# Stage-2 attention: two PSUM banks for the relative-value chunks, and a new order of work within each step on TensorE and ScalarE

A Trainium2 kernel in raw Bass, reviewed for correctness before it was run.

## The reference

~~~python
import numpy as np
import jax
import jax.numpy as jnp
def _softmax(x, axis=-1):
    return jax.nn.softmax(x, axis=axis)
def _gelu(x):
    return jax.nn.gelu(x, approximate=True)
def _silu(x):
    return jax.nn.silu(x)
def _sigmoid(x):
    return jax.nn.sigmoid(x)
def _layernorm(x, axis=-1, eps=1e-05):
    m = jnp.mean(x, axis=axis, keepdims=True)
    v = jnp.var(x, axis=axis, keepdims=True)
    return (x - m) / jnp.sqrt(v + eps)
def _scatter_add(tgt, idx, src, axis=0):
    return tgt.at[idx].add(src)
def _segment_sum(src, seg, n):
    return jax.ops.segment_sum(src, seg, n)
kernel_name = 'mk_lm_tower_d1_tok_ids1024_r4_8da2a8'
def setup_inputs(seed: int=0):
    np.random.seed(seed)
    _w = jnp.asarray
    def _rec_inputs():
        import jax
        import jax.numpy as jnp
        _rk = jax.random.key(seed)
        x = jax.random.randint(jax.random.fold_in(_rk, 1), (16, 256), 0, 12564, jnp.int32)
        return x
    x = _rec_inputs()
    def _L0_tok_setup():
        import jax, jax.numpy as jnp
        import numpy as np
        NUM_EMB = 50257
        EMB_DIM = 256
        RANK = 8
        LORA_ALPHA = 8
        SCALING = LORA_ALPHA / RANK ** 0.5
        key = jax.random.key(seed)
        k1, k2, k3, k4 = jax.random.split(key, 4)
        x = jax.random.randint(k1, (8, 1024), 0, NUM_EMB, dtype=jnp.int64)
        weight = jax.random.normal(k2, (NUM_EMB, EMB_DIM), dtype=jnp.float32)
        bound = float(np.sqrt(3.0) * np.sqrt(2.0 / 6.0) / np.sqrt(RANK))
        lora_A = jax.random.uniform(k3, (NUM_EMB, RANK), dtype=jnp.float32, minval=-bound, maxval=bound)
        lora_B = jax.random.normal(k4, (RANK, EMB_DIM), dtype=jnp.float32) * 0.02
        return {'x': x, 'weight': weight, 'lora_A': lora_A, 'lora_B': lora_B}
    _L0_tok_all = _L0_tok_setup()
    _L0_tok_in = {k: v for k, v in _L0_tok_all.items() if k in ('weight', 'lora_A', 'lora_B')}
    del _L0_tok_all
    def _L0_attn_setup():
        import math
        import jax, jax.numpy as jnp
        import numpy as np
        B, T, C, H = (8, 256, 256, 16)
        HD = C // H
        key = jax.random.key(seed)
        ks = jax.random.split(key, 7)
        return {'x': jax.random.normal(ks[0], (B, T, C), dtype=jnp.float32), 'Wattn': jax.random.normal(ks[1], (C, 3 * C), dtype=jnp.float32) * 0.02, 'battn': jax.random.normal(ks[2], (3 * C,), dtype=jnp.float32) * 0.02, 'Wproj': jax.random.normal(ks[3], (C, C), dtype=jnp.float32) * 0.02, 'bproj': jax.random.normal(ks[4], (C,), dtype=jnp.float32) * 0.02, 'embk': jax.random.normal(ks[5], (T, HD), dtype=jnp.float32) * 0.02, 'embv': jax.random.normal(ks[6], (T, HD), dtype=jnp.float32) * 0.02}
    _L0_attn_all = _L0_attn_setup()
    _L0_attn_in = {k: v for k, v in _L0_attn_all.items() if k in ('Wattn', 'battn', 'Wproj', 'bproj', 'embk', 'embv')}
    del _L0_attn_all
    def _L0_ffn_setup():
        import jax, jax.numpy as jnp
        import numpy as np
        DIM = 256
        DEPTH = 7
        PAR = 8
        N_NODES = 2 ** (DEPTH + 1) - 1
        WIDTH = PAR * N_NODES
        key = jax.random.key(seed)
        k1, k2, k3, k4 = jax.random.split(key, 4)
        init_k = float(np.sqrt(1.0 / DIM))
        init_k2 = float(np.sqrt(1.0 / ((DEPTH + 1) * PAR)))
        oldx = jax.random.normal(k1, (4, 512, DIM), dtype=jnp.float32)
        W_in = jax.random.uniform(k2, (WIDTH, DIM), jnp.float32, -init_k, init_k)
        b_in = jax.random.uniform(k3, (WIDTH,), jnp.float32, -init_k, init_k)
        W_out = jax.random.uniform(k4, (DIM, WIDTH), jnp.float32, -init_k2, init_k2)
        return {'oldx': oldx, 'W_in': W_in, 'b_in': b_in, 'W_out': W_out}
    _L0_ffn_all = _L0_ffn_setup()
    _L0_ffn_in = {k: v for k, v in _L0_ffn_all.items() if k in ('W_in', 'b_in', 'W_out')}
    del _L0_ffn_all
    return {'x': x, 'L0_tok_weight': _L0_tok_in['weight'], 'L0_tok_lora_A': _L0_tok_in['lora_A'], 'L0_tok_lora_B': _L0_tok_in['lora_B'], 'L0_attn_Wattn': _L0_attn_in['Wattn'], 'L0_attn_battn': _L0_attn_in['battn'], 'L0_attn_Wproj': _L0_attn_in['Wproj'], 'L0_attn_bproj': _L0_attn_in['bproj'], 'L0_attn_embk': _L0_attn_in['embk'], 'L0_attn_embv': _L0_attn_in['embv'], 'L0_ffn_W_in': _L0_ffn_in['W_in'], 'L0_ffn_b_in': _L0_ffn_in['b_in'], 'L0_ffn_W_out': _L0_ffn_in['W_out']}
def reference(x, L0_tok_weight, L0_tok_lora_A, L0_tok_lora_B, L0_attn_Wattn, L0_attn_battn, L0_attn_Wproj, L0_attn_bproj, L0_attn_embk, L0_attn_embv, L0_ffn_W_in, L0_ffn_b_in, L0_ffn_W_out):
    import jax
    import jax.numpy as jnp
    def _L0_tok_ref(x, weight, lora_A, lora_B):
        import jax, jax.numpy as jnp
        import numpy as np
        NUM_EMB = 50257
        EMB_DIM = 256
        RANK = 8
        LORA_ALPHA = 8
        SCALING = LORA_ALPHA / RANK ** 0.5
        base_out = weight[x]
        lora_out = jnp.einsum('bsr,rd->bsd', lora_A[x], lora_B)
        return base_out + lora_out * SCALING
    def _L0_attn_ref(x, Wattn, battn, Wproj, bproj, embk, embv):
        import math
        import jax, jax.numpy as jnp
        import numpy as np
        B, T, C, H = (8, 256, 256, 16)
        HD = C // H
        b, t, c = x.shape
        qkv = x @ Wattn + battn
        q, k, v = jnp.split(qkv, 3, axis=-1)
        q = q.reshape(b, t, H, HD).transpose(0, 2, 1, 3)
        k = k.reshape(b, t, H, HD).transpose(0, 2, 1, 3)
        v = v.reshape(b, t, H, HD).transpose(0, 2, 1, 3)
        idx = jnp.arange(t)
        rel = jnp.tril(idx[:, None] - idx[None, :])
        rk = embk[rel]
        rv = embv[rel]
        scale = 1.0 / math.sqrt(HD)
        att1 = jnp.einsum('bhtd,bhsd->bhts', q, k) * scale
        att2 = jnp.einsum('bhtd,tsd->bhts', q, rk)
        att = att1 + att2
        causal = idx[None, :] <= idx[:, None]
        att = jnp.where(causal[None, None], att, -jnp.inf)
        att = jax.nn.softmax(att, axis=-1)
        y1 = jnp.einsum('bhts,bhsd->bhtd', att, v)
        y2 = jnp.einsum('bhts,tsd->bhtd', att, rv)
        y = (y1 + y2).transpose(0, 2, 1, 3).reshape(b, t, c)
        return y @ Wproj + bproj
    def _L0_ffn_ref(oldx, W_in, b_in, W_out):
        import jax, jax.numpy as jnp
        import numpy as np
        DIM = 256
        DEPTH = 7
        PAR = 8
        N_NODES = 2 ** (DEPTH + 1) - 1
        WIDTH = PAR * N_NODES
        x = oldx.reshape(-1, DIM)
        B = x.shape[0]
        logits = x @ W_in.T + b_in
        decisions = (logits > 0).astype(jnp.int32).reshape(B, PAR, N_NODES)
        acts = jax.nn.silu(logits).reshape(B, PAR, N_NODES)
        current = jnp.zeros((B, PAR), dtype=jnp.int32)
        dmap = jax.nn.one_hot(current, N_NODES, dtype=acts.dtype)
        for d in range(DEPTH):
            cur_platform = 2 ** d - 1
            next_platform = 2 ** (d + 1) - 1
            moves = jnp.take_along_axis(decisions, current[..., None], axis=2)[..., 0]
            current = (current - cur_platform) * 2 + moves + next_platform
            dmap = dmap + jax.nn.one_hot(current, N_NODES, dtype=acts.dtype)
        masked = acts * jax.lax.stop_gradient(dmap)
        out = masked.reshape(B, WIDTH) @ W_out.T
        return out.reshape(oldx.shape)
    h = _L0_tok_ref(x, L0_tok_weight, L0_tok_lora_A, L0_tok_lora_B)
    h = h + _L0_attn_ref(_layernorm(h, axis=-1), L0_attn_Wattn, L0_attn_battn, L0_attn_Wproj, L0_attn_bproj, L0_attn_embk, L0_attn_embv)
    h = h + _L0_ffn_ref(_layernorm(h, axis=-1), L0_ffn_W_in, L0_ffn_b_in, L0_ffn_W_out)
    return h
_drawn_inputs = setup_inputs
def setup_inputs(seed=0):
    import zlib
    import numpy as np
    out = dict(_drawn_inputs(seed))
    spreads = {}
    factors = {'L0_attn_embk': 36.657, 'L0_attn_embv': 8.0, 'L0_attn_battn': 2.667}
    for name, (base, spread) in spreads.items():
        noise = np.random.default_rng([zlib.crc32(name.encode()), seed]).standard_normal(out[name].shape)
        drawn = base * np.exp(spread * noise) if base else spread * noise
        out[name] = jnp.asarray(drawn.astype(out[name].dtype))
    for name, factor in factors.items():
        out[name] = (out[name] * factor).astype(out[name].dtype)
    return out
~~~

## The kernel before

This version passed the check below.

Parts that the change does not touch are left out, as marked.

~~~python
import math
import numpy as np
import concourse.bass as bass
from concourse import mybir
from contextlib import ExitStack
F32 = mybir.dt.float32
BF16 = mybir.dt.bfloat16
F32R = mybir.dt.float32r
U32 = mybir.dt.uint32
ALU = mybir.AluOpType
ACT = mybir.ActivationFunctionType
AX = mybir.AxisListType
P = 128
BATCH, T, C, H = 16, 256, 256, 16
HD = C // H
TOK = BATCH * T
G = 8
GT = TOK // G
TILES = GT // P
GB = GT // T
BH = GB * H
CM = C // P
RANK = 8
LORA_SCALE = 8 / math.sqrt(RANK)
QK_SCALE = 1 / math.sqrt(HD)
EPS = 1e-5
PAR, DEPTH = 8, 7
WT = 2 * PAR
Q_PARTS = (0, 0, 1, 1, 0, 2)
K_PARTS = (0, 1, 0, 1, 2, 0)
KS = len(Q_PARTS) * HD
MASK = -1e30
SPAN = T + P
BLOCK = 8
JC = 16
QT = T // 4
def need(eng, sem, count):
    if not (isinstance(count, int) and count <= 0):
        eng.wait_ge(sem, count)
def apart(eng, waits_done):
    eng.sem_inc(waits_done, 1)
def first(g):
    return isinstance(g, int) and g == 0
def groups(eng, prologue, body, epilogue):
    prologue()
# ... lines 46 to 50 left out
def tower_kernel(nc, idx, tok_w, lora_a, lora_b, wattn, battn, vbias, wproj, bproj, embk_rev, embv_pad,
                 w_in, b_in, w_out, ident_in, tree_in, thr_in, out):
    ctx = ExitStack()
    with ctx:
        def sb(name, shape, dt=F32):
            return ctx.enter_context(nc.sbuf_tensor(name, shape, dt))
        def sem(name):
            return ctx.enter_context(nc.semaphore(name))
        def two(name):
            return [sem(f"{name}{n}") for n in range(2)]
        h_d = nc.dram_tensor("h_d", (TOK, C), F32, kind="Internal").ap()
        h2_d = nc.dram_tensor("h2_d", (TOK, C), F32, kind="Internal").ap()
        v_d = nc.dram_tensor("v_d", (TOK, C), F32, kind="Internal").ap()
        qk_d = nc.dram_tensor("qk_d", (2, 3, C, TOK), BF16, kind="Internal").ap()
        y1_d = nc.dram_tensor("y1_d", (C, TOK), F32, kind="Internal").ap()
        y2_d = nc.dram_tensor("y2_d", (C, TOK), F32, kind="Internal").ap()
        ps = ctx.enter_context(nc.psum_tensor("ps", [P, 8, 512], F32))
# ... lines 68 to 74 left out
        CONSTS = 16 * 5
# ... lines 76 to 80 left out
        def sb1(name, shape, dt=F32):
            return stage1.enter_context(nc.sbuf_tensor(name, shape, dt))
# ... lines 83 to 108 left out
        LN_LINKS = 7
# ... lines 110 to 136 left out
        def sb2(name, shape, dt=F32):
            return stage2.enter_context(nc.sbuf_tensor(name, shape, dt))
# ... lines 139 to 142 left out
        r_stack = sb2("r_stack", [KS + 1, SPAN], BF16)
        ekp = sb2("ekp", [HD, 3, T], BF16)
        rv = sb2("rv", [P, T, HD])
        wp = sb2("wp", [P, CM, C])
        bp = sb2("bp", [P, C])
# ... lines 148 to 152 left out
        y2s = sb2("y2s", [P, BH, QT])
        ek = y1s[0:HD, 0, :].rearrange("d (n t) -> d n t", n=2)
        y1c = sb2("y1c", [P, CM, GT])
        y2c = sb2("y2c", [P, CM, GT])
# ... lines 157 to 162 left out
        k_loaded, h_loaded = sem("k_loaded"), sem("h_loaded")
        att2_full, att2_copied, att1_full, scores_ready = (sem(n) for n in ("att2_full", "att2_copied", "att1_full", "scores_ready"))
        st_full, maxes, max_ready, exp_done, pt_full = (sem(n) for n in ("st_full", "maxes", "max_ready", "exp_done", "pt_full"))
        pt_copied = two("pt_copied")
        y1_full, y1_copied, y1_stored, y2_full, y2_copied, y2_stored = (sem(n) for n in ("y1_full", "y1_copied", "y1_stored", "y2_full", "y2_copied", "y2_stored"))
        yc_loaded, y_summed, inv_ready = sem("yc_loaded"), sem("y_summed"), sem("inv_ready")
        y_back, yn_ready, yt_full, yt_copied, proj_full, proj_ready, h2_ready, h2_stored = (
            sem(n) for n in ("y_back", "yn_ready", "yt_full", "yt_copied", "proj_full", "proj_ready", "h2_ready", "h2_stored"))
        A_USES = SPAN // JC
        STEPS = BH + 6
        A_AT = {}
        for n in range(A_USES):
            A_AT.setdefault(16 + n * (STEPS - 17) // A_USES, []).append(n)
        BACK_AT, YT_PE_AT, YT_AT, PROJ_AT = (24, 26), (28, 30), (29, 31), (32, 34)
        stage2.close()
        stage3 = ExitStack()
        def sb3(name, shape, dt=F32):
            return stage3.enter_context(nc.sbuf_tensor(name, shape, dt))
# ... lines 181 to 213 left out
        def _(sp):
# ... lines 215 to 238 left out
            def stack(which, dst, part_of, g, loaded):
                for n, part in enumerate(part_of):
                    src = qk_d[which, part, :, bass.ds(g * GT, GT)].rearrange("(h d) t -> d h t", d=HD)
                    sp.dma_start(dst[n * HD:(n + 1) * HD, :, :].rearrange("d (h b) t -> d h (b t)", h=H), src).then_inc(loaded, 16)
            def load_q(g, par):
                need(sp, y1_full, 4 * (g - 1))
# ... lines 245 to 249 left out
            def last1(g, half, par):
# ... lines 251 to 256 left out
                for n, part in enumerate(K_PARTS):
                    sp.dma_start(r_stack[n * HD:(n + 1) * HD, 0:T], ekp[:, part, :]).then_inc(ek_stacked, 16)
                store_qkv(g, half, par)
            sp.dma_start(ek[:, 0, :], embk_rev).then_inc(ek_loaded, 16)
            sp.dma_start(rv[:], bass.AP(embv_pad.tensor, 0, [[HD, P], [HD, T], [1, HD]])).then_inc(w2_loaded, 16)
            sp.dma_start(wp[:], wproj.rearrange("(m p) n -> p m n", p=P)).then_inc(w2_loaded, 16)
            sp.dma_start(bp[:], bproj.to_broadcast([P, C])).then_inc(w2_loaded, 16)
# ... lines 264 to 268 left out
            def tail(g):
                sp.wait_ge(y1_copied, 4 * (g + 1))
                apart(sp, sp_waited)
                for q in range(4):
                    dst = y1_d.rearrange("(a q d) t -> q d a t", q=4, d=HD)[q][:, :, bass.ds(g * GT, GT)]
                    sp.dma_start(dst, y1s[32 * q:32 * q + HD, :, :]).then_inc(y1_stored, 16)
                sp.wait_ge(y2_copied, 4 * (g + 1))
                apart(sp, sp_waited)
                for q in range(4):
                    for b in range(GB):
                        dst = y2_d.rearrange("(h d) t -> d h t", d=HD)[:, :, bass.ds(g * GT + b * T + q * QT, QT)]
                        src = y2s[32 * q:32 * q + HD, :, :].rearrange("p (h b) t -> p b h t", b=GB)[:, b]
                        sp.dma_start(dst, src).then_inc(y2_stored, 16)
                sp.wait_ge(y1_stored, 64 * (g + 1))
# ... lines 283 to 365 left out
        def _(act):
# ... lines 367 to 373 left out
            def back1(g, u0, u1):
                for u in range(u0, u1):
                    act.wait_ge(qk_full, 4 * g + u + 1)
                    need(act, qk_part3, 4 * g + u - 1)
                    need(act, parts_stored[u % 2], 16 * (2 * g + u // 2))
                    bias = small[:, u:u + 1] if u < 2 else small[:, 4 + u:5 + u]
                    for dst in (x32[u % 2][:], parts[u % 2][:, 0, :]):
                        ins = nc.scalar.activation(dst, ps[:, 5 + u % 2, :], ACT.Identity, bias=bias,
                                                   scale=1.0 if u < 2 else QK_SCALE)
                    ins.then_inc(qk_copied, 1)
            def body1(g, half, par):
                back1(g, 0, 2)
                front1(g + 1, half, 1 - par)
                back1(g, 2, 4)
            act.wait_ge(consts, CONSTS)
            act.wait_ge(kb_ready, 1)
            groups(act, lambda: front1(0, 0, 0), body1, lambda g, half, par: back1(g, 0, 4))
            act.wait_ge(stage1_done, 1)
            def copy_att2(g, half, par, n):
                if n == 0:
                    need(act, y2_full, 4 * (g - 1))
                act.wait_ge(att2_full, A_USES * g + n + 1)
                nc.scalar.activation(att[par][:, :, n * JC:(n + 1) * JC],
                                     ps[:, 1, :].rearrange("p (j x) -> p x j", x=BH), ACT.Copy).then_inc(att2_copied, 1)
            def exps(g, half, par, x):
                act.wait_ge(max_ready, BH * g + x + 1)
                need(act, pt_full, BH * g + x - 1)
                sc, pr = ps[:, 2 + x % 2, :], probs[x % 2]
                h, b = x // GB, x % GB
                nc.scalar.activation(pr[:, 0:P], sc[:, 0:P], ACT.Exp, bias=neg_max[:, x, 0:1],
                                     accum_out=sums[par][:, h, b, 0:1])
                nc.scalar.activation(pr[:, P:SPAN], sc[:, P:SPAN], ACT.Exp, bias=neg_max[:, x, 1:2],
                                     accum_out=sums[par][:, h, b, 1:2]).then_inc(exp_done, 1)
            def copy_pt(g, half, par, x):
                act.wait_ge(pt_full, BH * g + x + 1)
                nc.scalar.activation(att[par][:, x, :], ps[:, 4 + x % 2, 0:SPAN], ACT.Copy).then_inc(pt_copied[0], 1)
            def copy_y1(g, nb):
                act.wait_ge(y1_full, 4 * g + nb + 1)
                need(act, y1_stored, 64 * g)
                nc.scalar.activation(y1s[:, nb, :], ps[:, 6, :], ACT.Copy).then_inc(y1_copied, 1)
            def tail_yt(g, m):
                act.wait_ge(yt_full, 2 * g + m + 1)
                nc.scalar.activation(yt[:, m, :], ps[:, 7, :], ACT.Copy).then_inc(yt_copied, 1)
            def attention(g, half, par, following):
                for s in range(STEPS):
                    if 0 <= s - 2 < BH:
                        exps(g, half, par, s - 2)
                    if 0 <= s - 3 < BH // 2:
                        copy_pt(g, half, par, s - 3)
                    if s >= 13 and (s - 13) % BLOCK == 0:
                        copy_y1(g, (s - 13) // BLOCK)
                    if following:
                        for n in A_AT.get(s, ()):
                            copy_att2(g + 1, half + par, 1 - par, n)
                    if not first(g) and s in YT_AT:
                        tail_yt(g - 1, YT_AT.index(s))
            def first2():
                for n in range(A_USES):
                    copy_att2(0, 0, 0, n)
            def last2(g, half, par):
                attention(g, half, par, False)
                act.wait_ge(w3_loaded, 32)
                act.wait_ge(att1_full, BH * G)
                for p in range(PAR):
                    cols = slice(2 * P * p, 2 * P * (p + 1))
                    nc.scalar.activation(wi_hi[:, :, cols], wi[:, :, cols], ACT.Copy)
                    nc.scalar.activation(wo_hi[:, 2 * p:2 * p + 2, :], wo[:, 2 * p:2 * p + 2, :], ACT.Copy).then_inc(w_hi, 1)
                tail_yt(g, 0)
                tail_yt(g, 1)
            groups(act, first2, lambda g, half, par: attention(g, half, par, True), last2)
            def root3(g):
                act.wait_ge(var3, g + 1)
                nc.scalar.activation(ln3[:, 1, :], ln3[:, 0, :], ACT.Sqrt).then_inc(std3, 1)
            def copy_x3(g, par):
                act.wait_ge(x3_transposed, g + 1)
                nc.scalar.activation(x_hi[par][:], ps[:, 0:2, :], ACT.Copy).then_inc(x_rounded, 1)
            def silus(g, p):
                for m in range(2):
                    if m == 0:
                        act.wait_ge(dec_ready, PAR * g + p + 1)
                    else:
                        act.wait_ge(logit_full, WT * g + 2 * p + 2)
                    need(act, masked_ready, WT * g + 2 * (p - 2) + m + 1)
                    nc.scalar.activation(acts[p % 2][m][:], ps[:, 2 + m, :], ACT.Silu,
                                         bias=small[:, 8 + 2 * p + m:9 + 2 * p + m]).then_inc(acts_ready, 1)
            def high(g, p):
                for m in range(2):
                    act.wait_ge(masked_ready, WT * g + 2 * p + m + 1)
                    need(act, ffn_full, PAR * g + p - 1)
                    nc.scalar.activation(m_hi[p % 2][m][:], masked[p % 2][m][:], ACT.Copy).then_inc(hi_ready, 1)
            def first3():
                root3(0)
                copy_x3(0, 0)
            def trees(g, half, par, following):
                for p in range(PAR + 1):
                    if p < PAR:
                        silus(g, p)
                    if p >= 1:
                        high(g, p - 1)
                    if p == 3 and following:
                        root3(g + 1)
                    if p == 6 and following:
                        copy_x3(g + 1, 1 - par)
            groups(act, first3, lambda g, half, par: trees(g, half, par, True),
                   lambda g, half, par: trees(g, half, par, False))
        @block.vector
        def _(dve):
# ... lines 481 to 506 left out
                for u in range(u0, u1):
                    dve.wait_ge(qk_copied, 4 * g + u + 1)
                    nc.vector.tensor_tensor(rest[u % 2][:], x32[u % 2][:], parts[u % 2][:, 0, :], ALU.subtract).then_inc(qk_rest, 1)
                    dve.wait_ge(qk_rest, 4 * g + u + 1)
                    nc.vector.tensor_copy(parts[u % 2][:, 1, :], rest[u % 2][:]).then_inc(qk_part2, 1)
                    dve.wait_ge(qk_part2, 4 * g + u + 1)
                    nc.vector.tensor_tensor(parts[u % 2][:, 2, :], rest[u % 2][:], parts[u % 2][:, 1, :], ALU.subtract).then_inc(qk_part3, 1)
            def back1_v(g, half, par):
                for m in range(2):
                    dve.wait_ge(v_full, 2 * g + m + 1)
                    nc.vector.tensor_tensor(v_out[par][:, 2 * m:2 * m + 2, :], ps[:, 7, :].rearrange("p (i c) -> p i c", i=2),
                                            vb[:, :].unsqueeze(1).to_broadcast([P, 2, C]), ALU.add).then_inc(v_copied, 1)
            def body1(g, half, par):
                back1(g, half, par, 0, 2)
                front1(g + 1, half + par, 1 - par)
                back1_v(g, half, par)
                back1(g, half, par, 2, 4)
                need(dve, v_stored[1 - par], 16 * (half + par))
            def last1(g, half, par):
                back1(g, half, par, 0, 2)
                back1_v(g, half, par)
                back1(g, half, par, 2, 4)
            dve.wait_ge(w_loaded, 32)
            dve.wait_ge(psum_clear, 1)
            groups(dve, lambda: front1(0, 0, 0), body1, last1)
            def add(g, half, par, x):
                dve.wait_ge(att1_full, BH * g + x + 1)
                if x == 0:
                    dve.wait_ge(att2_copied, A_USES * (g + 1))
                row = att[par][:, x, :]
                nc.vector.tensor_tensor(row, ps[:, 0, 0:SPAN], row, ALU.add).then_inc(scores_ready, 1)
            def maxima(g, half, par, x):
                dve.wait_ge(st_full, BH * g + x + 1)
                nc.vector.tensor_reduce(neg_max[:, x, :], ps[:, 2 + x % 2, 0:SPAN].rearrange("p (n s) -> p n s", n=3),
                                        AX.X, ALU.max, negate=True).then_inc(maxes, 1)
                dve.wait_ge(maxes, BH * g + x + 1)
                nc.vector.tensor_tensor(neg_max[:, x, 1:2], neg_max[:, x, 1:2], neg_max[:, x, 2:3], ALU.min).then_inc(max_ready, 1)
            def copy_pt(g, half, par, x):
                dve.wait_ge(pt_full, BH * g + x + 1)
                nc.vector.tensor_copy(att[par][:, x, :], ps[:, 4 + x % 2, 0:SPAN]).then_inc(pt_copied[1], 1)
            def copy_y2(g, c):
                dve.wait_ge(y2_full, 4 * g + c + 1)
                need(dve, y2_stored, 128 * g)
                nc.vector.tensor_copy(y2s[:, :, c * JC:(c + 1) * JC],
                                      ps[:, 7, :].rearrange("p (j x) -> p x j", x=BH)).then_inc(y2_copied, 1)
            def tail_norm(g, par, a):
                if a == 0:
                    flat = sums[par][:].rearrange("p h b j -> p (h b j)")
                    need(dve, h2_ready, g)
                    nc.vector.reciprocal(flat, flat).then_inc(inv_ready, 1)
                    dve.wait_ge(inv_ready, g + 1)
                dve.wait_ge(y_back, 2 * g + a + 1)
                for j in range(2):
                    ins = nc.vector.tensor_tensor(
                        yn[:, 2 * a + j, :].rearrange("p (h d) -> p h d", h=H),
                        ps[:, 7, j * C:(j + 1) * C].rearrange("p (h d) -> p h d", h=H),
                        sums[par][:, :, a, j:j + 1].to_broadcast([P, H, HD]), ALU.mult)
                ins.then_inc(yn_ready, 1)
            def tail_proj(g, a):
                dve.wait_ge(proj_full, 2 * g + a + 1)
                nc.vector.tensor_tensor(yn[:, 2 * a:2 * a + 2, :], ps[:, 7, :].rearrange("p (i c) -> p i c", i=2),
                                        bp[:, :].unsqueeze(1).to_broadcast([P, 2, C]), ALU.add).then_inc(proj_ready, 1)
            def attention(g, half, par):
                for s in range(STEPS):
                    if s < BH:
                        add(g, half, par, s)
                    if not first(g) and s in (4, 8, 12, 16):
                        copy_y2(g - 1, s // 4 - 1)
                    if 0 <= s - 1 < BH:
                        maxima(g, half, par, s - 1)
                    if BH // 2 <= s - 3 < BH:
                        copy_pt(g, half, par, s - 3)
                    if not first(g):
                        if s - 1 in BACK_AT:
                            tail_norm(g - 1, 1 - par, BACK_AT.index(s - 1))
                        if s - 1 in PROJ_AT:
                            tail_proj(g - 1, PROJ_AT.index(s - 1))
            def last2(g, half, par):
                attention(g, half, par)
                for c in range(4):
                    copy_y2(g, c)
                for p in range(PAR):
                    cols = slice(2 * P * p, 2 * P * (p + 1))
                    dve.wait_ge(w_hi, p + 1)
                    nc.vector.tensor_tensor(wi_lo[:, :, cols], wi[:, :, cols], wi_hi[:, :, cols].bitcast(F32), ALU.subtract)
                    nc.vector.tensor_tensor(wo_lo[:, 2 * p:2 * p + 2, :], wo[:, 2 * p:2 * p + 2, :],
                                            wo_hi[:, 2 * p:2 * p + 2, :].bitcast(F32), ALU.subtract).then_inc(w_split, 1)
                for a in range(2):
                    tail_norm(g, par, a)
# ... lines 596 to 632 left out
            def trees(g, half, par, following):
                for p in range(PAR + 2):
# ... lines 635 to 638 left out
                    if p >= 2:
                        low(g, p - 2)
                    if p == 3 and following:
                        front3(g + 1, half + par, 1 - par)
                    if p == 7 and following:
                        low_x3(g + 1, 1 - par)
                finish(g, half, par)
# ... lines 646 to 653 left out
        def _(pe):
# ... lines 655 to 668 left out
            def front1_x(g, half, par):
                pe.wait_ge(xn_ready, g + 1)
                need(pe, xt_ready, g)
                for m in range(CM):
                    for i in range(TILES):
                        ins = nc.tensor.transpose(ps[:, 3 + m, i * P:(i + 1) * P], xn[:, i, m * P:(m + 1) * P], ident[:])
                ins.then_inc(x_transposed, 1)
            def qk(g, half, par, u0, u1):
                pe.wait_ge(xt_ready, g + 1)
                for u in range(u0, u1):
                    need(pe, qk_copied, 4 * g + u - 1)
                    for m in range(CM):
                        ins = nc.tensor.matmul(ps[:, 5 + u % 2, :], wa[:, m, u * P:(u + 1) * P], xt[par][:, m, :],
                                               start=(m == 0), stop=(m == CM - 1))
                    ins.then_inc(qk_full, 1)
            def value(g, half, par, a0, a1):
                for a in range(a0, a1):
                    need(pe, v_copied, 2 * g + a)
                    for i in range(2):
                        for m in range(CM):
                            t = 2 * a + i
                            ins = nc.tensor.matmul(ps[:, 7, i * C:(i + 1) * C], xt[par][:, m, t * P:(t + 1) * P],
                                                   wa[:, m, 2 * C:3 * C], start=(m == 0), stop=(m == CM - 1))
                    ins.then_inc(v_full, 1)
            def first1():
                front1_lora(0, 0, 0)
                front1_x(0, 0, 0)
            def body1(g, half, par):
                qk(g, half, par, 0, 2)
                front1_lora(g + 1, half + par, 1 - par)
                value(g, half, par, 0, 1)
                front1_x(g + 1, half, 1 - par)
                value(g, half, par, 1, 2)
                qk(g, half, par, 2, 4)
            def last1(g, half, par):
                qk(g, half, par, 0, 2)
                value(g, half, par, 0, 2)
                qk(g, half, par, 2, 4)
            pe.wait_ge(psum_clear, 1)
            groups(pe, first1, body1, last1)
            def relative_keys(g, half, par, n):
                if n == 0:
                    pe.wait_ge(q_loaded[par], 16 * len(Q_PARTS) * (half + 1))
                need(pe, att2_copied, A_USES * g + n)
                for j in range(JC):
                    col = n * JC + j
                    u = col if col < T else col - T
                    t = col if col < T else col - P
                    ins = nc.tensor.matmul(ps[:, 1, j * BH:(j + 1) * BH], r_stack[:, T - 1 - u:T - 1 - u + P],
                                           q_stack[par][:, :, t], start=True, stop=True)
                ins.then_inc(att2_full, 1)
            def keys(g, half, par, x):
                if x == 0:
                    pe.wait_ge(k_loaded, 16 * len(K_PARTS) * (g + 1))
                need(pe, scores_ready, BH * g + x)
                nc.tensor.matmul(ps[:, 0, 0:T], k_stack[:, x, 0:P], q_stack[par][0:KS, x, :], start=True, stop=True)
                nc.tensor.matmul(ps[:, 0, T:SPAN], k_stack[:, x, P:T], q_stack[par][0:KS, x, P:T],
                                 start=True, stop=True).then_inc(att1_full, 1)
            def copied(g, x):
                return pt_copied[x // (BH // 2)], BH // 2 * g + x % (BH // 2) + 1
            def to_rows(g, half, par, x):
                pe.wait_ge(scores_ready, BH * g + x + 1)
                need(pe, exp_done, BH * g + x - 1)
                for n in range(3):
                    ins = nc.tensor.transpose(ps[:, 2 + x % 2, n * P:(n + 1) * P], att[par][:, x, n * P:(n + 1) * P], ident[:])
                ins.then_inc(st_full, 1)
            def to_columns(g, half, par, x):
                pe.wait_ge(exp_done, BH * g + x + 1)
                if x >= 2:
                    pe.wait_ge(*copied(g, x - 2))
                else:
                    need(pe, pt_copied[1], BH // 2 * g)
                for n in range(3):
                    ins = nc.tensor.transpose(ps[:, 4 + x % 2, n * P:(n + 1) * P], probs[x % 2][:, n * P:(n + 1) * P], ident[:])
                ins.then_inc(pt_full, 1)
            def values(g, half, par, x):
                h, b = x // GB, x % GB
                q = h % 4
                if x == 0:
                    pe.wait_ge(v_loaded[par], 16 * (half + 1))
                if x % BLOCK == 0:
                    need(pe, y1_copied, 4 * g + x // BLOCK)
                pe.wait_ge(*copied(g, x))
                vh = v_in[par]
                nc.tensor.matmul(ps[32 * q:32 * q + HD, 6, b * T:(b + 1) * T], vh[:, 2 * b, h * HD:(h + 1) * HD],
                                 att[par][:, x, 0:T], start=(b == 0), stop=False, skip_group_check=True)
                ins = nc.tensor.matmul(ps[32 * q:32 * q + HD, 6, b * T + P:(b + 1) * T], vh[:, 2 * b + 1, h * HD:(h + 1) * HD],
                                       att[par][:, x, T:SPAN], start=False, stop=True, skip_group_check=True)
                if x % BLOCK == BLOCK - 1:
                    ins.then_inc(y1_full, 1)
            def relative_values(g, par, c, j0, j1):
                if j0 == 0:
                    if c == 0:
                        need(pe, proj_ready, 2 * g)
                    else:
                        pe.wait_ge(y2_copied, 4 * g + c)
                for j in range(j0, j1):
                    for q in range(4):
                        t = q * QT + c * JC + j
                        o = ps[32 * q:32 * q + HD, 7, j * BH:(j + 1) * BH]
                        ins = nc.tensor.matmul(o, rv[:, T - 1 - t, :], att[par][:, :, t], start=(j == 0), stop=(t < P),
                                               skip_group_check=True)
                        if t >= P:
                            ins = nc.tensor.matmul(o, rv[:, T - 1 - (t - P), :], att[par][:, :, t + P], start=False, stop=True,
                                                   skip_group_check=True)
                if j1 == JC:
                    ins.then_inc(y2_full, 1)
            def tail_back(g, a):
                if a == 0:
                    pe.wait_ge(y_summed, g + 1)
                    pe.wait_ge(y2_copied, 4 * (g + 1))
                else:
                    pe.wait_ge(yn_ready, 2 * g + 1)
                for j in range(2):
                    for m in range(CM):
                        t = 2 * a + j
                        ins = nc.tensor.transpose(ps[:, 7, j * C + m * P:j * C + (m + 1) * P], y1c[:, m, t * P:(t + 1) * P], ident[:])
                ins.then_inc(y_back, 1)
            def tail_yt(g, m):
                if m == 0:
                    pe.wait_ge(yn_ready, 2 * (g + 1))
                else:
                    pe.wait_ge(yt_copied, 2 * g + 1)
                for i in range(TILES):
                    ins = nc.tensor.transpose(ps[:, 7, i * P:(i + 1) * P], yn[:, i, m * P:(m + 1) * P], ident[:])
                ins.then_inc(yt_full, 1)
            def tail_proj(g, a):
                if a == 0:
                    pe.wait_ge(yt_copied, 2 * (g + 1))
                else:
                    pe.wait_ge(proj_ready, 2 * g + 1)
                for i in range(2):
                    for m in range(CM):
                        t = 2 * a + i
                        ins = nc.tensor.matmul(ps[:, 7, i * C:(i + 1) * C], yt[:, m, t * P:(t + 1) * P], wp[:, m, :],
                                               start=(m == 0), stop=(m == CM - 1))
                ins.then_inc(proj_full, 1)
            def attention(g, half, par, following):
                for s in range(STEPS):
                    more = A_AT.get(s, ()) if following else ()
                    if s < BH:
                        keys(g, half, par, s)
                    if not first(g) and s < 16:
                        relative_values(g - 1, 1 - par, s // 4, s % 4 * 4, s % 4 * 4 + 4)
                    for n in more[:1]:
                        relative_keys(g + 1, half + par, 1 - par, n)
                    if 0 <= s - 1 < BH:
                        to_rows(g, half, par, s - 1)
                    if 0 <= s - 3 < BH:
                        to_columns(g, half, par, s - 3)
                    if 0 <= s - 5 < BH:
                        values(g, half, par, s - 5)
                    for n in more[1:]:
                        relative_keys(g + 1, half + par, 1 - par, n)
                    if not first(g):
                        for step, at_steps in ((tail_back, BACK_AT), (tail_yt, YT_PE_AT), (tail_proj, PROJ_AT)):
                            if s in at_steps:
                                step(g - 1, at_steps.index(s))
            def first2():
                for n in range(A_USES):
                    relative_keys(0, 0, 0, n)
            def last2(g, half, par):
                attention(g, half, par, False)
                for c in range(4):
                    relative_values(g, par, c, 0, JC)
                for step in (tail_back, tail_yt, tail_proj):
                    step(g, 0)
                    step(g, 1)
            pe.wait_ge(w2_loaded, 48)
            pe.wait_ge(ones_ready, 5)
            pe.wait_ge(ek_stacked, 16 * len(K_PARTS))
            groups(pe, first2, lambda g, half, par: attention(g, half, par, True), last2)
            def front3(g, half, par):
                pe.wait_ge(xn3_ready, g + 1)
                need(pe, xt3_ready, g)
                for m in range(CM):
                    for i in range(TILES):
                        ins = nc.tensor.transpose(ps[:, m, i * P:(i + 1) * P], xn3[:, i, m * P:(m + 1) * P], ident[:])
                ins.then_inc(x3_transposed, 1)
            def logits(g, par, p):
                for m in range(2):
                    need(pe, acts_ready, WT * g + 2 * (p - 1) + m + 1)
                    if m == 0:
                        need(pe, dec_ready, PAR * g + p)
                    if first(g) and m == 0:
                        pe.wait_ge(w_split, p + 1)
                    w = (2 * p + m) * P
                    terms = [(a, b, k) for k in range(CM) for a, b in ((wi_hi, x_hi), (wi_lo, x_hi), (wi_hi, x_lo))]
                    for n, (a, b, k) in enumerate(terms):
                        ins = nc.tensor.matmul(ps[:, 2 + m, :], a[:, k, w:w + P], b[par][:, k, :], start=(n == 0),
                                               stop=(n == len(terms) - 1))
                    ins.then_inc(logit_full, 1)
            def reach(g, p):
                pe.wait_ge(dec_ready, PAR * g + p + 1)
# ... lines 863 to 865 left out
            def combine(g, p):
                for m in range(2):
                    pe.wait_ge(lo_ready, WT * g + 2 * p + m + 1)
                    if p == 0 and m == 0:
                        need(pe, out_ready, g)
                    for i in range(TILES):
                        for n, (a, b) in enumerate(((m_hi, wo_hi), (m_hi, wo_lo), (m_lo, wo_hi))):
                            ins = nc.tensor.matmul(
                                ps[:, 6 + i // 2, (i % 2) * C:(i % 2 + 1) * C], a[p % 2][m][:, i * P:(i + 1) * P],
                                b[:, 2 * p + m, :], start=(p == 0 and m == 0 and i % 2 == 0 and n == 0),
                                stop=(p == PAR - 1 and m == 1 and n == 2), skip_group_check=True)
                ins.then_inc(ffn_full, 1)
            def trees(g, half, par, following):
                pe.wait_ge(xt3_ready, g + 1)
                for p in range(PAR + 3):
# ... lines 881 to 884 left out
                    if p >= 3:
                        combine(g, p - 3)
                    if p == 6 and following:
                        front3(g + 1, half, 1 - par)
            pe.wait_ge(tree_ready, 1)
            groups(pe, lambda: front3(0, 0, 0), lambda g, half, par: trees(g, half, par, True),
                   lambda g, half, par: trees(g, half, par, False))
def tree_constants():
    tree, turns = np.zeros((P, 2 * P), np.float32), np.zeros((2 * P,), np.float32)
    for n in range(2 ** (DEPTH + 1) - 1):
        col = n if n < P - 1 else n + 1
        at = n
        while at:
            up, right = (at - 1) // 2, at % 2 == 0
            tree[up, col] = 1.0 if right else -1.0
            turns[col] += right
            at = up
    return tree, np.ascontiguousarray((turns - 0.5).reshape(2, P).T)
def kernel(x, L0_tok_weight, L0_tok_lora_A, L0_tok_lora_B, L0_attn_Wattn, L0_attn_battn, L0_attn_Wproj,
# ... lines 904 to 913 left out
    arrays = {
# ... lines 915 to 923 left out
        "embk_rev": np.asarray(L0_attn_embk)[::-1].T,
        "embv_pad": np.concatenate([embv[::-1], np.zeros((P - 1, HD), embv.dtype)]),
        "w_in": by_tile(np.asarray(L0_ffn_W_in)).T,
        "b_in": by_tile(np.asarray(L0_ffn_b_in)).reshape(WT, P).T,
# ... lines 928 to 934 left out
    args = [nc.dram_tensor(k, v.shape, mybir.dt.from_np(v.dtype), kind="ExternalInput").ap() for k, v in arrays.items()]
    out = nc.dram_tensor("out", (TOK, C), F32, kind="ExternalOutput").ap()
# ... lines 937 to 940 left out
~~~

## The change

The four relative-value chunks of a group all went through PSUM bank 7, so each chunk had to wait until VectorE had copied the one before it. Bank 1 holds the relative-key scores, which are produced only from step 16 on and so leave it idle in steps 0 to 15. Odd chunks now go to bank 1 and even chunks stay in bank 7, so TensorE can fill one bank while VectorE drains the other. TensorE also issues the transposes that the softmax waits for before the relative-value matmuls, and ScalarE empties the y1 bank at the start of its step.

~~~diff
--- before.py
+++ after.py
@@ -415,14 +415,14 @@
                 act.wait_ge(yt_full, 2 * g + m + 1)
                 nc.scalar.activation(yt[:, m, :], ps[:, 7, :], ACT.Copy).then_inc(yt_copied, 1)
             def attention(g, half, par, following):
                 for s in range(STEPS):
+                    if s >= 13 and (s - 13) % BLOCK == 0:
+                        copy_y1(g, (s - 13) // BLOCK)
                     if 0 <= s - 2 < BH:
                         exps(g, half, par, s - 2)
                     if 0 <= s - 3 < BH // 2:
                         copy_pt(g, half, par, s - 3)
-                    if s >= 13 and (s - 13) % BLOCK == 0:
-                        copy_y1(g, (s - 13) // BLOCK)
                     if following:
                         for n in A_AT.get(s, ()):
                             copy_att2(g + 1, half + par, 1 - par, n)
                     if not first(g) and s in YT_AT:
@@ -547,9 +547,9 @@
             def copy_y2(g, c):
                 dve.wait_ge(y2_full, 4 * g + c + 1)
                 need(dve, y2_stored, 128 * g)
                 nc.vector.tensor_copy(y2s[:, :, c * JC:(c + 1) * JC],
-                                      ps[:, 7, :].rearrange("p (j x) -> p x j", x=BH)).then_inc(y2_copied, 1)
+                                      ps[:, 7 if c % 2 == 0 else 1, :].rearrange("p (j x) -> p x j", x=BH)).then_inc(y2_copied, 1)
             def tail_norm(g, par, a):
                 if a == 0:
                     flat = sums[par][:].rearrange("p h b j -> p (h b j)")
                     need(dve, h2_ready, g)
@@ -709,8 +709,10 @@
             def relative_keys(g, half, par, n):
                 if n == 0:
                     pe.wait_ge(q_loaded[par], 16 * len(Q_PARTS) * (half + 1))
                 need(pe, att2_copied, A_USES * g + n)
+                if n == 0:
+                    need(pe, y2_copied, 4 * (g - 1))
                 for j in range(JC):
                     col = n * JC + j
                     u = col if col < T else col - T
                     t = col if col < T else col - P
@@ -759,14 +761,16 @@
             def relative_values(g, par, c, j0, j1):
                 if j0 == 0:
                     if c == 0:
                         need(pe, proj_ready, 2 * g)
+                    elif c == 1:
+                        pe.wait_ge(att2_copied, A_USES * (g + 1 if isinstance(g, int) and g == G - 1 else g + 2))
                     else:
-                        pe.wait_ge(y2_copied, 4 * g + c)
+                        pe.wait_ge(y2_copied, 4 * g + c - 1)
                 for j in range(j0, j1):
                     for q in range(4):
                         t = q * QT + c * JC + j
-                        o = ps[32 * q:32 * q + HD, 7, j * BH:(j + 1) * BH]
+                        o = ps[32 * q:32 * q + HD, 7 if c % 2 == 0 else 1, j * BH:(j + 1) * BH]
                         ins = nc.tensor.matmul(o, rv[:, T - 1 - t, :], att[par][:, :, t], start=(j == 0), stop=(t < P),
                                                skip_group_check=True)
                         if t >= P:
                             ins = nc.tensor.matmul(o, rv[:, T - 1 - (t - P), :], att[par][:, :, t + P], start=False, stop=True,
@@ -807,16 +811,16 @@
                 for s in range(STEPS):
                     more = A_AT.get(s, ()) if following else ()
                     if s < BH:
                         keys(g, half, par, s)
+                    if 0 <= s - 1 < BH:
+                        to_rows(g, half, par, s - 1)
+                    for n in more[:1]:
+                        relative_keys(g + 1, half + par, 1 - par, n)
+                    if 0 <= s - 3 < BH:
+                        to_columns(g, half, par, s - 3)
                     if not first(g) and s < 16:
                         relative_values(g - 1, 1 - par, s // 4, s % 4 * 4, s % 4 * 4 + 4)
-                    for n in more[:1]:
-                        relative_keys(g + 1, half + par, 1 - par, n)
-                    if 0 <= s - 1 < BH:
-                        to_rows(g, half, par, s - 1)
-                    if 0 <= s - 3 < BH:
-                        to_columns(g, half, par, s - 3)
                     if 0 <= s - 5 < BH:
                         values(g, half, par, s - 5)
                     for n in more[1:]:
                         relative_keys(g + 1, half + par, 1 - par, n)
~~~

## The check

The check is the build for the chip, then a run in the instruction-level simulator with its race detector on. The run must end, and the outputs must be finite and agree with the reference within bounds. The ways it can end:

A. it passes
B. a data race: two accesses to the same memory (SBUF, PSUM or DRAM) that nothing orders, a PSUM bank conflict among them
C. a semaphore race: a wait that different increments can meet, or an increment or clear that is not ordered with a wait and can change what the wait sees
D. deadlock or hang: instructions wait on each other for ever, whether the build finds the cycle, the simulator stops, or the run times out
E. NaN or inf turns up in an output or on the way
F. wrong values: finite, but they differ from the reference by more than the check allows
G. a read of memory that was never written or still holds another tile's data, or an access out of bounds
H. the build refuses the kernel: no space, an operand or instruction that the hardware rules do not allow, or a check of the builder such as low-precision accumulation
I. the chip stops the program with an error

## The review, before the run

**Bank 1, the riskiest place.** It now has two uses: att2 (`relative_keys`, read by ScalarE) and odd y2 chunks (`relative_values`, read by VectorE).

- att2 to y2: chunk 1 waits for `att2_copied` at `A_USES * (g + 2)`. In `attention(g)` the argument is g-1, so the count is 24(g+1). That is every copy through group g, the last at ScalarE step 36 of `attention(g-1)`.
- Last group: `attention(7)` calls with 6, giving 24*8 = 192. `last2` calls with 7, where g+2 would ask for 216 of 192 and hang; the `g == G - 1` branch gives 192. This needs an integer g in the epilogue. The code of `groups` is not shown, but `first(g)` uses the same convention.
- Chunk 1 to chunk 3: the wait `4 * g + c - 1` is 4g+2, so chunk 1 has been copied.
- y2 to att2: `relative_keys(g+1)` with n=0 waits for `y2_copied` at 4g, which includes chunk 3 of group g-1. For groups 0 and 1 the count is at most 0 and is skipped; no odd chunk exists yet.
- Chunk 3 of group 6 to chunk 1 of group 7 has no `relative_keys` between. `tail_back(6)`, earlier on TensorE, waited for `y2_copied` at 28.
- Stage 3 reuses bank 1 in `front3`, after `tail_back(7)` waited for 32.
- ScalarE and VectorE reads of bank 1 are ordered through TensorE in both directions.

**Bank 7.** Chunk 0 waits for `proj_ready` 2g. Chunk 2 waits for 4g+1, so chunk 0 has been copied. `tail_back` still waits for all four copies.

**Written bits.** At j=0 each of the four q matmuls has `start=True` and clears bank 1 in its own quadrant. Later columns overwrite, and the second matmul for t >= P adds. Bank 7 already worked this way over old data. Steps 4–7 and 12–15 contain no `relative_keys`, since `A_AT` begins at 16. Partitions 16–31 of each quadrant keep finite att2 data; `copy_y2` reads them, but the store takes only `32 * q:32 * q + HD`. Nothing unwritten is read.

**Deadlock.**
- TensorE step 16 waits for VectorE's `copy_y2(g-1, 3)`. Before it VectorE needs `add(16)`, whose `keys(16)` is issued earlier in that step, and `maxima(14)`, whose `to_rows(14)` is in step 15. Chunk 3 ends in step 15. No cycle.
- Chunk 2 (step 8) and chunk 3 (step 12) need VectorE's copies from steps 4 and 8.
- `relative_keys` n=1 needs copy n=0 at ScalarE step 16, behind `copy_pt(13)`; `to_columns(13)` precedes n=1 in TensorE step 16.
- `copy_y1` at ScalarE steps 13, 21, 29 and 37 needs `values` 7, 15, 23 and 31 at TensorE steps 12, 20, 28 and 36. Those need ScalarE work only from earlier steps. `values(8)` in step 13 then gets its copy.
- `copy_y2` needs `y2_stored` 128*g, which is eight stores of 16 as before.

**Effects of the reordering.** `st_full` and `pt_full` no longer imply that step's relative-value matmuls are done. Their waiters write `neg_max`, `probs` and `att[par]`, while `relative_values` reads `att[1 - par]`. Overwriting that is guarded by `y2_full` in `copy_att2`. `relative_values` still precedes `values`, so what `y1_full` implies is unchanged.

**Semaphores.** `y2_copied` is raised only by VectorE and `att2_copied` only by ScalarE, each in order, and thresholds never fall. Three consecutive waits with loop-dependent counts already occur in `back1`.

**Shapes and numerics.** A chunk is 16*32 = 512 fp32, one full bank. c is a Python integer in both places, so the bank index is static. The arithmetic is unchanged.

**Least trust:** the `att2_copied` threshold for chunk 1, because of its special last case.

A 0.92, B 0.02, C 0.01, D 0.02, E 0.005, F 0.01, G 0.005, H 0.01, I 0.00

Forecast: A.

## The result

The version passed the check.

## Which parts matter

Each of these was run through the same check:

- the change without its part at lines 419 to 419 (from `if 0 <= s - 2 < BH:`) of the kernel before: deadlocked ("DeadlockException: Deadlock detected! / simulate(): machine quiescent with 19 timeline(s) still parked — deadlock: /   core 0 I-1150: parked on SemWait { wait: SyncWait { sync_type: semaphore, id: 155, ant_name: Some("pt_full"), wait_mode: sem_ge_imm, wait_value: Some(12), wait_reg: None }, receive_overhead_ns: 8 }")
- the change without its part at lines 551 to 551 (from `ps[:, 7, :].rearrange("p (j x) -> p x j", x=BH)).then_inc(y2_copied, 1`) of the kernel before: failed with a data race ("PsumBankConflict: PSUM bank conflict (core 0): DVE READ(ps) and the earlier PE WRITE(ps) both use PSUM bank 7, partitions 0-31, and nothing orders them: the earlier instruction is PE instruction #1609 and engine DVE is only synchronized with PE instructions through #1596. Two engines may not access one 2048-byte PSUM bank within the same 32-partition quadrant at the same time, reads included and whether or not their bytes overlap (here partitions 0-15 on PE and 0-127 on DVE): the bank is one single-ported RAM per partition and the hardware does not arbit")
- the change without its part at lines 763 to 764 (from `else:`) of the kernel before: passed the check

## Why

**Relative keys into bank 1, then odd y2 chunks.** `copy_att2` on ScalarE reads bank 1 and `relative_values` with c=1 later writes it. The change adds a wait on `att2_copied` at `A_USES * (g + 2)`. Called from `attention(g)` with g-1, this is 24(g+1).

The run without lines 763–764 puts the old `else` back: chunks 1 to 3 wait for `y2_copied` at `4 * g + c`, and nothing there names `att2_copied`. It passed, so the order can be had without this explicit wait. By the code, it is already there. `add` waits at x == 0 for `att2_copied` at `A_USES * (g + 1)`, and `keys(1)` in TensorE step 1 waits for the `scores_ready` that this add raises. Chunk 1 comes in step 4. In the reverted run there is a second path: `copy_y2(g-1, 0)` follows `add(g, …, 0)` on VectorE.

The new wait could still do harm by being too large. `att2_copied` ends at 24*8 = 192, and `g + 2` at g = 7 would ask for 216. The pass shows that the `g == G - 1` branch is taken in the epilogue.

**Odd chunk 3, then the next relative keys.** `relative_keys(g+1)` with n == 0 sits in TensorE step 16, because `A_AT` begins at 16. `copy_y2(g-1, 3)` is in VectorE step 16. The scores awaited by TensorE up to that point come from `add(15)`, in VectorE step 15, so they do not cover the copy. In the code printed, only `need(pe, y2_copied, 4 * (g - 1))`, which is 4g here, orders the two. TensorE also waits for `q_loaded` at n == 0, and most of the `sp` code around that load is left out. Unless that code gives the order too, dropping the new wait should give a bank 1 conflict between VectorE's read and TensorE's write (not run).

**Same bank, two chunks apart.** Chunk 2 waits for 4g+1, so chunk 0 has left bank 7. Chunk 3 waits for 4g+2, so chunk 1 has left bank 1. The looser count is safe only if the copy reads the bank that its chunk used.

The run without line 551 shows this. `copy_y2` then always reads bank 7, and the check stopped on "DVE READ(ps) and the earlier PE WRITE(ps) both use PSUM bank 7, partitions 0-31". The write covers "partitions 0-15 on PE", which fits a q=0 matmul of `relative_values`; the tail steps write all 128 partitions. By the waits, the pair is the copy of chunk 1 against the matmuls of chunk 2: chunk 2 waits for no copy after copy 0, and copy 1 waits for no chunk after chunk 1. Copy 3 follows chunk 2 through `y2_full`. Without the conflict, odd chunks would also have held the wrong data (not run).

**The y1 copy on ScalarE.** The run without line 419 omits the inserted call; the deletion at the old place evidently stays, so no `copy_y1` is left. In group 0, TensorE step 13 runs `to_columns(10)` and then `values(8)`; `to_columns(11)` follows in step 14. On ScalarE, step 14 holds `exps(12)` and then `copy_pt(11)`, which waits for `pt_full` at 12. `values(8)` waits for `y1_copied` at 1, which nothing raises, so `to_columns(11)` is never reached and `pt_full` stays at 11. That fits the printed wait value of 12.

In the full version `copy_y1(0)` stands in ScalarE step 13 and needs only `values(7)` from TensorE step 12.

**What the evidence does not settle.** No run keeps `copy_y1` at its old place or restores the old TensorE order, so neither move is shown to be needed. No run drops the new `y2_copied` wait. The version with no added order at all before chunk 1 was not run either. No timing is shown.

## On a chip

No chip run is shown. The Trainium skill's "PSUM — Partial Sum Buffer" page says that two engines on one bank and quadrant at once raise an error, so the semaphore order on banks 1 and 7 matters there as it does in the simulator, where the pass found no conflict. Whether the second bank and the new order save time is open.

## The review in hindsight

The forecast was right. The deciding steps were the check that the `att2_copied` count can be reached, the `y2_copied` count before `relative_keys`, and the finding that chunk 2 needs only copy 0 and chunk 3 only copy 1.

One omission concerns the place it named as weakest: "**Least trust:** the `att2_copied` threshold for chunk 1, because of its special last case." The reason given was sound, since a count that is too high would hang. But the review named no other wait that orders att2 before chunk 1. The run that put the old waits back passed without it. `add` at x == 0 waits for the same count, and `keys(1)` waits on that add, so TensorE already had the order by step 1. Only the danger of a threshold that is too high remained, and the review did work that out: 216 against 192.

Of the two added waits, the one with no second guard in the code printed is the new `y2_copied` wait in `relative_keys`. The review listed it correctly but did not ask whether anything else covered it. The deadlock section was sound: it put `copy_y1` at step 13 against `values(7)` at step 12.

## What to carry to other kernels

When a ring of one PSUM bank becomes two, move the writer and the reader together, and loosen the wait only with both of them moved. With the reader left on the old bank, the check reported a bank conflict, because the looser wait no longer protected that read.

For each new wait, ask which existing waits on the same engine already imply it. Here `keys(1)` already implies the added `att2_copied` wait by the code, and the run with the old waits passed, so the danger left in that wait was asking for too much. A version with neither wait before chunk 1 was not run.

When a call is moved within a loop, check that exactly one copy of it remains: with none, the semaphore it raises stops and the engines park far from the cause.
